# A change to a kernel

A Trainium2 kernel in raw Bass. Each change is traced through the code before it is run; then its result is given, and at the end why.

## The inputs

The reference program's inputs, by name, type and shape:

~~~text
x: float32 [8, 256, 128]
ctx_1024: float32 [8, 1601, 128]
mask_SxS2_fk0: float32 [256, 1601]
g_xattn: float32 [1]
g_ffn: float32 [1]
L0_xattn_Wq: float32 [128, 128]
L0_xattn_bq: float32 [128]
L0_xattn_Wk: float32 [128, 128]
L0_xattn_bk: float32 [128]
L0_xattn_Wv: float32 [128, 128]
L0_xattn_bv: float32 [128]
L0_xattn_Wo: float32 [128, 128]
L0_xattn_bo: float32 [128]
L0_ffn_W_fc: float32 [512, 128]
L0_ffn_b_fc: float32 [512]
L0_ffn_A_fc: float32 [16, 128]
L0_ffn_B_fc: float32 [512, 16]
L0_ffn_W_proj: float32 [128, 512]
L0_ffn_b_proj: float32 [128]
L0_ffn_A_proj: float32 [16, 512]
L0_ffn_B_proj: float32 [128, 16]
~~~

## The kernel

This version passes the check below. Parts that the changes do not touch are left out, as marked.

~~~python
import concourse.bass as bass
from concourse import mybir
from contextlib import ExitStack
def flamingo_block(nc, io):
    fp32, bf16, i32 = mybir.dt.float32, mybir.dt.bfloat16, mybir.dt.int32
    ALU = mybir.AluOpType
    ACT = mybir.ActivationFunctionType
    AX = mybir.AxisListType
    B, S, D = io["x"].shape
    KEYS = io["ctx_1024"].shape[1]
    F = io["L0_ffn_W_fc"].shape[0]
    RANK = io["L0_ffn_A_fc"].shape[0]
    P = 128
    NH, HD = 16, D // 16
    HG = 4
    G = NH // HG
    QT = S // P
    KT = -(-KEYS // P)
    TAIL = KEYS - (KT - 1) * P
    BANK = 512
    HALF = (KEYS + 1) // 2
    PARTS = 3
# ... lines 23 to 25 left out
    TR = TERMS * HD
    XR = 2 * PARTS
    KR = XR + TR
    FC = F // P
# ... lines 30 to 32 left out
    PLAIN_TOP = 1024.0
    EPS = 1e-5
    QMAX = 127.0
# ... lines 36 to 41 stand in the diff
    def settled(eng, sem_, value):
        eng.wait_ge(sem_, value)
        eng.sem_inc(passed, 1)
    def cuts(width):
        return [(a, min(a + BANK, width)) for a in range(0, width, BANK)]
    with ExitStack() as ctx:
        def sb(name, shape, dt):
            return ctx.enter_context(nc.sbuf_tensor(name, shape, dt))
        def sem(name):
            return ctx.enter_context(nc.semaphore(name))
        ps = ctx.enter_context(nc.psum_tensor("ps", [P, 8, BANK], fp32))
# ... lines 53 to 66 stand in the diff
        b_qk = sb("b_qk", [P, 3], fp32)
        bv_all = sb("bv_all", [P, D], fp32)
        w_o = sb("w_o", [P, G, D], fp32)
# ... lines 70 to 78 stand in the diff
        rng = sb("rng", [P, 4], fp32)
        stat_t = sb("stat_t", [PARTS, 1], fp32)
        stat_d = sb("stat_d", [PARTS, PARTS], fp32)
# ... lines 82 to 84 left out
        half_neg = sb("half_neg", [P, B * QT], fp32)
# ... lines 86 to 91 left out
        mx_res = sb("mx_res", [P, 2, HG * QT], fp32)
        mx_bf = sb("mx_bf", [P, 2, HG * QT, PARTS], bf16)
        w_fcT = sb("w_fcT", [P, F], fp32)
# ... lines 95 to 108 stand in the diff
        k_full = pt_flat[:, 0:2 * KEYS].rearrange("p (b k) -> p b k", b=2)
        qn = ot_flat[:, 0:TOK].rearrange("p (t d) -> p t d", d=D)
        qc = ot_flat[:, TOK:2 * TOK].rearrange("p (t d) -> p t d", d=D)
# ... lines 112 to 118 left out
        mT_res = k_op[:, m_off + 2 * KT * S:m_off + 4 * KT * S].bitcast(fp32)
        mask0 = v_in[:, :, :].rearrange("p t d -> p (t d)")[:, 0:KEYS]
        m0_off = m_off + 4 * KT * S
# ... lines 122 to 127 stand in the diff
        wf_b = v_op[:, 3, 0:4, :, :].rearrange("p t h c -> p (t h c)")
        wf_r = v_in[:, 0:4, :].rearrange("p t d -> p (t d)")
        wp_r = v_in[:, 4:8, :].rearrange("p t d -> p (t d)")
        inv_s = sb("inv_s", [P, 4], fp32)
        a_fc = sb("a_fc", [RANK, D], fp32)
        bl_fc = sb("bl_fc", [P, FC, RANK], fp32)
        a_pj = v_op[0:RANK, 0, 4:8, :, :].rearrange("p t h c -> p (t h c)")
# ... lines 135 to 146 stand in the diff
        passed = sem("passed")
        x_loaded = sem("x_loaded")
        proj_loaded = sem("proj_loaded")
        mask_loaded = sem("mask_loaded")
        ffn_loaded = sem("ffn_loaded")
        wo_loaded = sem("wo_loaded")
        consts = sem("consts")
# ... lines 154 to 160 left out
        xnT_sb = sem("xnT_sb")
# ... lines 162 to 166 left out
        mT_ps = sem("mT_ps")
        mT_sb = sem("mT_sb")
        mT_split = sem("mT_split")
        m0_split = sem("m0_split")
        ext_in = sem("ext_in")
        ext_flag = sem("ext_flag")
        ext_out = sem("ext_out")
        stat_ready = sem("stat_ready")
        stat_ps = sem("stat_ps")
        stat_diag = sem("stat_diag")
        stat_bc = sem("stat_bc")
        flag_ready = sem("flag_ready")
        wq_ready = sem("wq_ready")
# ... lines 180 to 182 left out
        weff_sb = sem("weff_sb")
        v_op_set = sem("v_op_set")
        ctx_loaded = [sem(f"ctx_loaded{p}") for p in range(2)]
        kv_stored = [sem(f"kv_stored{p}") for p in range(2)]
        ctxT_ps = sem("ctxT_ps")
# ... lines 188 to 191 left out
        v_ev = sem("v_ev")
        k_split = sem("k_split")
        kq_loaded = [sem(f"kq_loaded{g}") for g in range(G)]
        v_loaded = sem("v_loaded")
        v_op_ready = sem("v_op_ready")
# ... lines 197 to 202 left out
        s2_ready = sem("s2_ready")
        exp_done = sem("exp_done")
        pv_done = sem("pv_done")
# ... lines 206 to 217 stand in the diff
        h_sb = sem("h_sb")
        out_ps = sem("out_ps")
        out_ready = sem("out_ready")
        out_stored = [sem(f"out_stored{p}") for p in range(2)]
        block = ctx.enter_context(nc.Block())
        TT = (KT + 3) // 4
        CH = cuts(KEYS)
# ... lines 225 to 227 left out
        def _(sp):
            sp.dma_start(x_sb[:, :, :], io["x"].rearrange("b (t p) d -> p (b t) d", p=P)).then_inc(x_loaded, 16)
# ... lines 230 to 233 left out
            sp.dma_start(bv_all[:, :], io["L0_xattn_bv"].rearrange("(a d) -> a d", a=1).to_broadcast([P, D])).then_inc(proj_loaded, 16)
            sp.dma_start(mask_q[:, :, :], io["mask_SxS2_fk0"].rearrange("(t p) k -> p t k", p=P)).then_inc(mask_loaded, 16)
            sp.dma_start(mask0[:, :], io["mask_SxS2_fk0"][0:1, :].to_broadcast([P, KEYS])).then_inc(mask_loaded, 16)
            sp.wait_ge(wq_ready, 1)
            for j in range(HG):
                sp.dma_start(w_o[32 * j:32 * j + HD, :, :],
                             io["L0_xattn_Wo"].rearrange("(g j d) n -> j d g n", g=G, j=HG)[j]).then_inc(wo_loaded, 16)
            sp.dma_start(w_o[HD:HD + 1, 0, :], io["L0_xattn_bo"].rearrange("(a d) -> a d", a=1)).then_inc(wo_loaded, 16)
            sp.wait_ge(m0_split, 1)
            for a in range(PARTS):
                sp.dma_start(ext[PARTS + a:PARTS + a + 1, :], m0_hi[0:1, a * KEYS:(a + 1) * KEYS]).then_inc(ext_in, 16)
# ... lines 245 to 249 left out
            def load_ctx(b, p):
                full = (KT - 1) * P
                sp.dma_start(ctx_in[:, p, 0:KT - 1, :],
                             io["ctx_1024"][b, 0:full, :].rearrange("(t p) d -> p t d", p=P)).then_inc(ctx_loaded[p], 16)
                sp.dma_start(ctx_in[0:TAIL, p, KT - 1, :], io["ctx_1024"][b, full:KEYS, :]).then_inc(ctx_loaded[p], 16)
            def store_kv(b, p):
                for a in range(PARTS):
# ... lines 257 to 280 stand in the diff
                    sp.dma_start(kv_k[XR + HD * r0:XR + HD * (r0 + np_), g, :, :],
                                 k_scr[b, h0:h0 + HG, 0:np_, :, :].rearrange("h a d k -> (a d) h k")).then_inc(kq_loaded[g], 16)
                src = q_scr[h0:h0 + HG, :, :, bass.ds(b * S, S)].rearrange("h t d s -> (t d) h s")
                sp.dma_start(q1_op[XR:KR, g, :, :], src).then_inc(kq_loaded[g], 16)
                sp.dma_start(q2_op[XR:KR, g, :].rearrange("r (h s) -> r h s", h=HG), src).then_inc(kq_loaded[g], 16)
# ... lines 286 to 293 stand in the diff
                    if g == 0:
                        sp.wait_ge(v_op_ready, G * i)
                        load_v(i)
                    sp.wait_ge(o_done, G * i + g + 1)
                    load_unit(i, g)
            def store_out(b, p):
                sp.dma_start(io["out"][b].rearrange("(t p) d -> p t d", p=P), out_sb[:, p, :, :]).then_inc(out_stored[p], 16)
            with sp.Fori(0, B // 2) as i:
                for p in range(2):
                    sp.wait_ge(out_ready, QT * (2 * i + p + 1))
                    store_out(2 * i + p, p)
            for p in range(2):
                sp.wait_ge(out_stored[p], 16 * (B // 2 + 1))
        @block.gpsimd
        def _(pool):
            n = [0]
            def link(ins):
                n[0] += 1
                ins.then_inc(pool_chain, 1)
                pool.wait_ge(pool_chain, n[0])
# ... lines 314 to 317 left out
            nc.gpsimd.tensor_copy(identb[:, :], ident[:, :]).then_inc(consts, 1)
            link(nc.gpsimd.memset(sel[:, :], 0.0))
            nc.gpsimd.affine_select(out=sel[:, :].rearrange("p (j r) -> p j r", j=HG), in_=sel[:, :].rearrange("p (j r) -> p j r", j=HG),
                                    compare_op=ALU.not_equal, fill=1.0, base=-HD,
                                    pattern=[[-32, HG], [0, 32]], channel_multiplier=1).then_inc(consts, 1)
            link(nc.gpsimd.memset(ones_m[:, :], 0.0))
# ... lines 324 to 330 stand in the diff
            nc.gpsimd.tensor_tensor(ln_rstd[:, :], ln_var[:, :], half_neg[:, :], ALU.pow).then_inc(rstd_ready, 1)
            for t0, t1 in ((0, KT - 1), (KT - 1, KT)):
                rows = P if t0 == 0 else TAIL
# ... lines 334 to 337 left out
                link(nc.gpsimd.tensor_copy(maskT[0:rows, t0:t1, 0, :], full))
                link(nc.gpsimd.tensor_tensor(res, full, maskT[0:rows, t0:t1, 0, :], ALU.subtract))
# ... lines 340 to 346 stand in the diff
            def spread_v(b, g):
                src = v_in[:, :, HD * HG * g:HD * HG * (g + 1)].rearrange("p t (h d) -> p t h d", h=HG)
                nc.gpsimd.tensor_copy(v_op[:, g, 0:KT - 1, :, 0:HD], src[:, 0:KT - 1])
                nc.gpsimd.tensor_copy(v_op[0:TAIL, g, KT - 1, :, 0:HD], src[0:TAIL, KT - 1]).then_inc(v_op_ready, 1)
            def split_max(u, par):
                settled(pool, mx_ready, u + 1)
                nc.gpsimd.tensor_copy(mx_bf[:, par, :, 0], mx_neg[:, par, :]).then_inc(mx_split, 1)
                pool.wait_ge(mx_split, 4 * u + 1)
                nc.gpsimd.tensor_tensor(mx_res[:, par, :], mx_neg[:, par, :], mx_bf[:, par, :, 0], ALU.subtract).then_inc(mx_split, 1)
                settled(pool, mx_split, 4 * u + 2)
# ... lines 357 to 363 stand in the diff
                split_max(nxt, (g + 1) % 2)
                if g == G - 1:
# ... lines 366 to 371 left out
            with pool.Fori(0, B - 1) as i:
                for g in range(G):
# ... lines 374 to 387 stand in the diff
            act.dma_start(wp_in, io["L0_ffn_W_proj"]).then_inc(ffn_loaded, 16)
            act.dma_start(gates[:, 0:1], io["g_xattn"].rearrange("(a d) -> a d", a=1).to_broadcast([P, 1])).then_inc(ffn_loaded, 16)
            act.dma_start(gates[:, 1:2], io["g_ffn"].rearrange("(a d) -> a d", a=1).to_broadcast([P, 1])).then_inc(ffn_loaded, 16)
# ... lines 391 to 396 left out
            act.dma_start(b_pj[:, :], io["L0_ffn_b_proj"].rearrange("(a d) -> a d", a=1).to_broadcast([P, D])).then_inc(ffn_loaded, 16)
            act.wait_ge(ffn_loaded, 160)
            act.activation(tgates[:, :], gates[:, :], ACT.Tanh).then_inc(act_chain, 1)
# ... lines 400 to 402 left out
            nc.scalar.mul(blT_pj[:, :], bank(6)[0:RANK, 0:D], 2.0).then_inc(lora_sb, 1)
            for c in range(4):
                act.wait_ge(xnT_ps, c + 1)
                act.activation(xnT[:, c * BANK:(c + 1) * BANK], bank(c), ACT.Copy).then_inc(xnT_sb, 1)
# ... lines 407 to 414 left out
            for t in range(KT):
                r = key_rows(t)
                act.wait_ge(mT_ps, t + 1)
                act.activation(mT_full[0:r, t * S:(t + 1) * S], bank(4 + t % 2)[0:r, 0:S], ACT.Copy).then_inc(mT_sb, 1)
            act.wait_ge(weff_ps, 1)
            act.activation(w_fcT[:, :], bank(6), ACT.Copy).then_inc(weff_sb, 1)
            act.wait_ge(weff_ps, 2)
            act.activation(w_pjT[:, :, :].rearrange("p c d -> p (c d)"), bank(7), ACT.Copy).then_inc(weff_sb, 1)
# ... lines 423 to 425 left out
            with act.Fori(0, B // 2) as i:
                for p in range(2):
                    b = 2 * i + p
                    def take_ctx(c):
                        m = TT * b + c
                        lo, hi = CH[c]
                        act.wait_ge(v_ps, m + 1)
                        act.wait_ge(ctxT_ps, m + 1)
                        act.activation(ctxT[:, p, lo:hi], bank(c % 2)[:, 0:hi - lo], ACT.Copy).then_inc(ctxT_sb, 1)
                    def take_k(c):
                        m = TT * b + c
                        lo, hi = CH[c]
                        act.wait_ge(k_ps, m + 1)
                        act.activation(k_full[:, p, lo:hi], bank(2 + c % 2)[:, 0:hi - lo], ACT.Identity, bias=b_qk[:, 1:2])
                        act.activation(k_pool[:, p, 0, lo:hi], bank(2 + c % 2)[:, 0:hi - lo], ACT.Identity, bias=b_qk[:, 1:2]).then_inc(k_ev, 1)
                    act.wait_ge(k_split, b + 1)
                    act.wait_ge(kv_stored[p], 80 * (i + 1))
# ... lines 443 to 447 left out
            def take_max(u, g):
                act.wait_ge(mxT_ps, u + 1)
                act.activation(q2_op[0:PARTS, g, :], bank(6 + g % 2)[:, :].bitcast(bf16)[0:PARTS, :], ACT.Copy).then_inc(mxT_sb, 1)
            def unit(i, g, last):
                for t in range(KT):
                    step = KT * (G * i + g) + t
                    r = key_rows(t)
                    slot = (KT * g + t) % 4
                    for h in range(2):
# ... lines 457 to 459 left out
                        act.activation(pt[0:r, slot, h * BANK:(h + 1) * BANK], bank(4 + h)[0:r, :], ACT.Exp).then_inc(exp_done, 1)
# ... lines 461 to 463 left out
            with act.Fori(0, B - 1) as i:
                for g in range(G):
# ... lines 466 to 472 stand in the diff
                    act.wait_ge(xT2_ps, b + 1)
                    act.activation(x_nT[:, p, :], bank(3)[:, 0:S], ACT.Copy).then_inc(xT2_sb, 1)
                    for c in range(FC):
                        if c % 2 == 0:
                            act.wait_ge(h_ps, FC // 2 * b + c // 2 + 1)
# ... lines 478 to 480 left out
        def _(dve):
            n = [0]
            def link(ins):
                n[0] += 1
                ins.then_inc(dve_chain, 1)
# ... lines 486 to 492 stand in the diff
            dve.wait_ge(x_loaded, 16)
            link(nc.vector.reduce_sum(ln_sum[:, :], x_sb[:, :, :], AX.X))
            link(nc.vector.tensor_scalar(ln_mean[:, :], ln_sum[:, :], 1.0 / D, None, ALU.mult))
            link(nc.vector.tensor_tensor(qc[:, :, :], x_sb[:, :, :], bc(ln_mean[:, :]), ALU.subtract))
            link(nc.vector.tensor_tensor(qsq[:, :, :], qc[:, :, :], qc[:, :, :], ALU.mult))
            nc.vector.reduce_sum(ln_var[:, :], qsq[:, :, :], AX.X).then_inc(ln_ready, 1)
# ... lines 499 to 502 left out
            nc.vector.tensor_tensor(qn[:, :, :], qc[:, :, :], bc(ln_rstd[:, :]), ALU.mult).then_inc(xn_ready, 1)
# ... lines 504 to 506 left out
            nc.vector.tensor_tensor(m0_hi[0:1, 2 * KEYS:3 * KEYS], m0_res[0:1, :], m0_hi[0:1, KEYS:2 * KEYS], ALU.subtract).then_inc(m0_split, 1)
# ... lines 508 to 518 left out
            nc.vector.tensor_reduce(stat[:, 1:2], wp_in, AX.X, ALU.max, apply_absolute_value=True).then_inc(stat_ready, 1)
            dve.wait_ge(stat_ps, 1)
            link(nc.vector.reduce_max(stat_t[:, :], bank(5)[0:PARTS, 0:P], AX.X))
            nc.vector.tensor_scalar(stat_d[:, :], ident[0:PARTS, 0:PARTS], stat_t[:, 0:1], None, ALU.mult).then_inc(stat_diag, 1)
# ... lines 523 to 540 left out
            nc.vector.tensor_tensor(q_bf[:, 2, :], q_res[:, :], q_bf[:, 1, :], ALU.subtract).then_inc(q_split, 1)
            dve.wait_ge(ext_in, 48)
            dve.wait_ge(consts, 7)
            nc.vector.tensor_scalar(extf[:, :], ext[:, :], plain[0:XR, 0:1], None, ALU.mult).then_inc(ext_flag, 1)
# ... lines 545 to 548 left out
            with dve.Fori(0, B // 2) as i:
                for p in range(2):
                    b = 2 * i + p
                    dve.wait_ge(kv_stored[p], 80 * (i + 1))
                    for c in range(TT):
                        dve.wait_ge(v_ps, TT * b + c + 1 + 8)
                        tiles = min(4, KT - 4 * c)
                        rows = P if tiles == 4 else TAIL
                        nc.vector.tensor_tensor(v_out[0:rows, p, 4 * c:4 * c + tiles, :],
                                                bank(4 + c % 2)[0:rows, 0:tiles * D].rearrange("p (t d) -> p t d", d=D),
                                                bv_all[0:rows, :].unsqueeze(1).to_broadcast([rows, tiles, D]),
                                                ALU.add).then_inc(v_ev, 1)
                    dve.wait_ge(k_ev, TT * (b + 1) + 2)
                    nc.vector.tensor_tensor(k_res[:, :], k_full[:, p, :], k_pool[:, p, 0, :], ALU.subtract).then_inc(ksub, 1)
                    dve.wait_ge(ksub, 2 * b + 1)
                    nc.vector.tensor_copy(k_pool[:, p, 1, :], k_res[:, :]).then_inc(ksub, 1)
                    dve.wait_ge(ksub, 2 * b + 2)
                    nc.vector.tensor_tensor(k_pool[:, p, 2, :], k_res[:, :], k_pool[:, p, 1, :], ALU.subtract).then_inc(k_split, 1)
            def chunk(i, g, c):
                u = G * i + g
                qh, half = c // 2, c % 2
                lo = half * HALF
# ... lines 571 to 574 left out
                nc.vector.tensor_tensor_reduce(out=two[:, 0:width], in0=two[:, 0:width],
                                               in1=mask_q[:, qh % QT, lo:lo + width], scale=1.0, scalar=-3.4e38,
                                               op0=ALU.add, op1=ALU.max,
                                               accum_out=mx_part[:, g % 2, qh, half:half + 1]).then_inc(s1_done, 1)
                if c == CHUNKS - 1:
# ... lines 580 to 595 stand in the diff
                chunk(0, 1, c)
            with dve.Fori(0, B - 1) as i:
                for g in range(G):
# ... lines 599 to 639 stand in the diff
                for t in range(QT):
                    dve.wait_ge(out_ps, QT * b + t + 1)
                    nc.vector.scalar_tensor_tensor(out=out_sb[:, p, t, :], in0=bank(6 + t)[:, 0:D],
                                                   scalar=tgates[:, 1:2], in1=x_res[:, p, t, :],
# ... lines 644 to 650 stand in the diff
            pe.wait_ge(consts, 7)
            pe.wait_ge(ffn_loaded, 160)
            for c in range(FC):
                m = nc.tensor.transpose(bank(7)[0:RANK, c * P:(c + 1) * P], bl_fc[:, c, :], ident[:, :])
            m.then_inc(lora_ps, 1)
            nc.tensor.transpose(bank(6)[0:RANK, 0:P], bl_pj[:, :], ident[:, :]).then_inc(lora_ps, 1)
# ... lines 657 to 662 left out
            for c in range(4):
                pe.wait_ge(xnT_sb, c + 1)
                nc.tensor.matmul(bank(c), w_qkv[:, 0, :], xnT[:, c * BANK:(c + 1) * BANK], start=True, stop=True).then_inc(q_ps, 1)
# ... lines 666 to 675 left out
            nc.tensor.transpose(bank(5)[0:PARTS, 0:P], stat[:, :], ident[:, :]).then_inc(stat_ps, 1)
            pe.wait_ge(stat_diag, 1)
            nc.tensor.matmul(bank(5)[:, 0:PARTS], ones_f[:, :], stat_d[:, :], start=True, stop=True).then_inc(stat_ps, 1)
# ... lines 679 to 694 left out
            with pe.Fori(0, B // 2) as i:
                for p in range(2):
                    b = 2 * i + p
                    def turn(c):
                        pe.wait_ge(ctxT_sb, TT * b + c + 1)
# ... lines 700 to 702 left out
                        m.then_inc(ctxT_ps, 1)
                    def project(c):
                        n_ = TT * b + c
                        lo, hi = CH[c]
                        pe.wait_ge(ctxT_sb, n_ + 1 + 2)
                        pe.wait_ge(k_ev, n_ + 1)
                        nc.tensor.matmul(bank(2 + c % 2)[:, 0:hi - lo], w_qkv[:, 1, :], ctxT[:, p, lo:hi],
                                         start=True, stop=True).then_inc(k_ps, 1)
                        pe.wait_ge(v_ev, n_ + 1)
# ... lines 712 to 716 left out
                    pe.wait_ge(ctx_loaded[p], 32 * (i + 1))
# ... lines 718 to 723 left out
            def chunk(i, g, c):
                u = G * i + g
                slot = g % G
                qh, half = c // 2, c % 2
                h, qt = qh // QT, qh % QT
                lo = half * HALF
                width = min(HALF, KEYS - lo)
# ... lines 731 to 745 stand in the diff
                m.then_inc(mxT_ps, 1)
            def sweep2(i, g, t, arm):
                slot = g % G
# ... lines 749 to 752 left out
                for k in range(2):
# ... lines 754 to 756 left out
                    if arm == "general":
                        for a in range(PARTS):
                            nc.tensor.matmul(out.rearrange("p (h s) -> p h s", h=2), identb[0:r, 0:r],
# ... lines 760 to 766 stand in the diff
                        m = nc.tensor.matmul(out, ones_m[:, 0:r], q2_op[:, slot, 2 * k * S:(2 * k + 2) * S],
                                             start=False, stop=True)
                    m.then_inc(s2_ready, 1)
            def multiply_v(i, g, t):
                step = KT * (G * i + g) + t
                r = key_rows(t)
                if t == 0:
                    pe.wait_ge(v_op_ready, G * i + g + 1)
                pe.wait_ge(exp_done, 2 * step + 2)
                for h in range(HG):
                    m = nc.tensor.matmul(bank(6 + g % 2)[32 * h:32 * h + 32, 0:S], v_op[0:r, g, t, h, :],
# ... lines 778 to 783 stand in the diff
                    if t + 1 < KT:
# ... lines 785 to 792 stand in the diff
                            chunk(i, ahead, c % CHUNKS)
                    multiply_v(i, g, t)
            def either(body):
                with pe.If(general != 0):
# ... lines 797 to 828 stand in the diff
                    m = nc.tensor.matmul(bank(4 + c // 2)[:, (c % 2) * S:(c % 2 + 1) * S], w_fcT[:, c * P:(c + 1) * P],
                                         x_nT[:, p, :], start=True, stop=True)
                    if c % 2:
                        m.then_inc(h_ps, 1)
                for t in range(QT):
                    for c in range(FC):
                        pe.wait_ge(h_sb, FC * b + c + 1)
                        m = nc.tensor.matmul(bank(6 + t)[:, 0:D], hT[:, p, c, t * P:(t + 1) * P], w_pjT[:, c, :],
                                             start=(c == 0), stop=(c == FC - 1))
# ... lines 838 to 844 stand in the diff
        'L0_ffn_B_fc', 'L0_ffn_W_proj', 'L0_ffn_b_proj', 'L0_ffn_A_proj', 'L0_ffn_B_proj']
def kernel(**inputs):
# ... lines 847 to 852 left out
    for name in _INS:
        a = _np.ascontiguousarray(inputs[name])
        arrays[f"in_{name}"] = a
        io[name] = nc.dram_tensor(f"in_{name}", a.shape, _mybir.dt.from_np(a.dtype), kind="ExternalInput").ap()
    shape = arrays["in_x"].shape
    io["out"] = nc.dram_tensor("out_0", shape, _mybir.dt.float32, kind="ExternalOutput").ap()
# ... lines 859 to 861 left out
~~~

## The check

Each version is built for the chip and then run in the instruction-level simulator with its race detector on. The run must end, and the outputs must be finite and agree with the reference within bounds. A version can fail by a data race, a semaphore race, a deadlock, NaN or inf, wrong values, a read of memory that it has not written, or a refusal by the build. The simulator fills memory that was never written with NaN and refuses most reads of bytes that still belong to an earlier tile. The race detector takes semaphore waits and drains, with what follows from them, as order. Queue order serves between TensorE's matmuls and transposes, except in the row-tile case below; on another engine it does not order a compute instruction's write after an earlier compute instruction's read, whatever the distance. It also counts as data races, when nothing orders them, two engines on one PSUM bank and 32-partition quadrant, reads included; two matmuls from different row tiles of one tiling mode into one bank and quadrant; and two Pool instructions in which different Q7 cores both read or both write the same 16 partitions, the cores being counted from each operand's start partition. A wait on an engine's compute instruction covers its earlier compute instructions. Most reads of SBUF or PSUM bytes last written under another tensor's name are refused, padding included.

## Change 1, to the kernel above

~~~diff
--- before.py
+++ after.py
@@ -36,6 +36,8 @@
     MAGIC = 1.5 * 2.0 ** 23
     CHUNKS = 2 * QT * HG
     LEAD = 5
+    R_STEP, INV_STEP, Y_STEP = 2, 3, 7
+    LN_STEPS = (0, 2, 4, 6, 8, 12)
     MX_STEP = 10
     def key_rows(t):
         return P if t < KT - 1 else TAIL
@@ -53,14 +55,15 @@
         def bank(n):
             return ps[:, n, :]
         k_op = sb("k_op", [P, G * HG * KEYS], bf16)
-        q1_op = sb("q1_op", [KR, G, HG, S], bf16)
-        q2_op = sb("q2_op", [KR, G, HG * S], bf16)
+        q1_op = sb("q1_op", [P, G, HG, S], bf16)
+        q2_op = sb("q2_op", [P, G, HG * S], bf16)
         v_in = sb("v_in", [P, KT, D], fp32)
         v_op = sb("v_op", [P, G, KT, HG, 32], fp32)
         mask_q = sb("mask_q", [P, QT, KEYS], fp32)
         maskT = sb("maskT", [P, KT, PARTS, S], bf16)
-        x_sb = sb("x_sb", [P, B * QT, D], fp32)
-        ot = sb("ot", [P, B * G, S], fp32)
+        x_all = sb("x_all", [P, QT + B * QT, D], fp32)
+        x_sb = x_all[:, QT:, :]
+        work = sb("work", [P, B * G * S], fp32)
         pt = sb("pt", [P, 4, HG * S], fp32)
         junk = sb("junk", [P, HALF], fp32)
         w_qkv = sb("w_qkv", [P, 3, D], fp32)
@@ -70,9 +73,8 @@
         sel = sb("sel", [P, P], fp32)
         ident = sb("ident", [P, P], fp32)
         identb = sb("identb", [P, P], bf16)
-        ones_m = sb("ones_m", [KR, P], bf16)
+        ones_m = sb("ones_m", [P, P], bf16)
         ones_f = sb("ones_f", [PARTS, P], fp32)
-        ext = sb("ext", [XR, KEYS], bf16)
         gates = sb("gates", [P, 2], fp32)
         tgates = sb("tgates", [P, 2], fp32)
         stat = sb("stat", [P, PARTS], fp32)
@@ -95,14 +97,17 @@
         w_pjT = sb("w_pjT", [P, FC, D], fp32)
         b_fc = sb("b_fc", [P, FC], fp32)
         b_pj = sb("b_pj", [P, D], fp32)
-        l_sum = sb("l_sum", [P, 2, QT], fp32)
-        l_rstd = sb("l_rstd", [P, 2, QT], fp32)
+        l_sum = sb("l_sum", [P, QT], fp32)
+        l_mean = sb("l_mean", [P, QT], fp32)
+        l_var = sb("l_var", [P, QT], fp32)
+        l_rstd = sb("l_rstd", [P, QT], fp32)
         kv_k = k_op[:, :].rearrange("p (g h k) -> p g h k", g=G, h=HG)
-        k_pool = k_op[:, 0:2 * PARTS * KEYS].rearrange("p (b a k) -> p b a k", b=2, a=PARTS)
-        off = 2 * PARTS * KEYS + (2 * PARTS * KEYS) % 2
-        v_out = k_op[:, off:off + 4 * KT * D].bitcast(fp32).rearrange("p (b t d) -> p b t d", b=2, t=KT)
-        k_res = k_op[:, off + 4 * KT * D:off + 4 * KT * D + 2 * KEYS].bitcast(fp32)
-        ot_flat = ot[:, :, :].rearrange("p u s -> p (u s)")
+        off = 2 * HG * KEYS
+        k_pool = k_op[:, off:off + 2 * PARTS * KEYS].rearrange("p (b a k) -> p b a k", b=2, a=PARTS)
+        v_flat = v_op[:, :, :, :, :].rearrange("p g t h c -> p (g t h c)")
+        v_out = v_flat[:, 0:2 * KT * D].rearrange("p (b t d) -> p b t d", b=2, t=KT)
+        k_res = v_flat[:, 2 * KT * D:2 * KT * D + KEYS]
+        ot_flat = work[:, :]
         ctx_in = ot_flat[:, 0:2 * KT * D].rearrange("p (b t d) -> p b t d", b=2, t=KT)
         ctxT = ot_flat[:, 2 * KT * D:2 * KT * D + 2 * KEYS].rearrange("p (b k) -> p b k", b=2)
         pt_flat = pt[:, :, :].rearrange("p n s -> p (n s)")
@@ -122,6 +127,7 @@
         m0_hi = k_op[:, m0_off:m0_off + PARTS * KEYS]
         m0_res = q_res[:, 0:KEYS]
         extf = junk[:, :].bitcast(bf16)[0:XR, 0:KEYS]
+        ext = v_op[0:XR, 2, 4:KT, :, :].rearrange("p t h c -> p (t h c)").bitcast(bf16)[:, 0:KEYS]
         wf_in = v_op[:, 0, 0:4, :, :].rearrange("p t h c -> p (t h c)")
         wp_in = v_op[:, 1, 0:4, :, :].rearrange("p t h c -> p (t h c)")
         wf_a = v_op[:, 2, 0:4, :, :].rearrange("p t h c -> p (t h c)")
@@ -135,12 +141,19 @@
         bl_pj = sb("bl_pj", [P, RANK], fp32)
         blT_fc = v_op[0:RANK, 1, 4:8, :, :].rearrange("p t h c -> p (t h c)")
         blT_pj = sb("blT_pj", [RANK, D], fp32)
-        v_flat = v_op[:, :, :, :, :].rearrange("p g t h c -> p (g t h c)")
-        x_mid, x_res, x_c, x_n, out_sb = [
-            v_flat[:, k * 2 * QT * D:(k + 1) * 2 * QT * D].rearrange("p (b t d) -> p b t d", b=2, t=QT) for k in range(5)]
-        x_nT = v_flat[:, 10 * QT * D:12 * QT * D].rearrange("p (b s) -> p b s", b=2)
-        otn = pt_flat[:, 0:2 * G * S].rearrange("p (b g s) -> p b g s", b=2, g=G)
-        hT = pt_flat[:, 2 * G * S:2 * G * S + 2 * FC * S].rearrange("p (b c s) -> p b c s", b=2, c=FC)
+        out_sb = v_flat[:, 0:2 * QT * D].rearrange("p (b t d) -> p b t d", b=2, t=QT)
+        x_nT = v_flat[:, 2 * QT * D:4 * QT * D].rearrange("p (b s) -> p b s", b=2)
+        x_nS = v_flat[:, 4 * QT * D:6 * QT * D].rearrange("p (b t d) -> p b t d", b=2, t=QT)
+        x_res = v_flat[:, 6 * QT * D:8 * QT * D].rearrange("p (b t d) -> p b t d", b=2, t=QT)
+        hT = pt_flat[:, 0:2 * FC * S].rearrange("p (b c s) -> p b c s", b=2, c=FC)
+        o_raw = work[:, 0:2 * S].rearrange("p (b s) -> p b s", b=2)
+        o_inv = work[:, 2 * S:3 * S]
+        otn = work[:, 3 * S:3 * S + G * S].rearrange("p (g s) -> p g s", g=G)
+        w0 = 7 * S
+        x_c = work[:, w0:w0 + QT * D].rearrange("p (t d) -> p t d", t=QT)
+        x_q = work[:, w0 + QT * D:w0 + 2 * QT * D].rearrange("p (t d) -> p t d", t=QT)
+        w1 = w0 + 2 * QT * D
+        x_n = work[:, w1:w1 + (1 + B) * QT * D].rearrange("p (t d) -> p t d", d=D)
         k_scr = nc.dram_tensor("k_scr", [B, NH, PARTS, HD, KEYS], bf16, kind="Internal").ap()
         q_scr = nc.dram_tensor("q_scr", [NH, TERMS, HD, B * S], bf16, kind="Internal").ap()
         v_scr = nc.dram_tensor("v_scr", [B, KT, P, D], fp32, kind="Internal").ap()
@@ -206,12 +219,16 @@
         o_done = sem("o_done")
         r_ps = sem("r_ps")
         r_inv = sem("r_inv")
-        otn_sb = sem("otn_sb")
+        o_norm = sem("o_norm")
         y_ps = sem("y_ps")
         mid_ready = sem("mid_ready")
-        mid_sum = sem("mid_sum")
-        mid_rstd = sem("mid_rstd")
+        ln2 = sem("ln2")
+        var2 = sem("var2")
+        rstd2 = sem("rstd2")
         xn2_ready = sem("xn2_ready")
+        work_set = sem("work_set")
+        stage_ready = sem("stage_ready")
+        zeroed = sem("zeroed")
         xT2_ps = sem("xT2_ps")
         xT2_sb = sem("xT2_sb")
         h_ps = sem("h_ps")
@@ -257,24 +274,29 @@
                     sp.dma_start(k_scr[b, :, a, :, :], k_pool[:, p, a, :]).then_inc(kv_stored[p], 16)
                 sp.dma_start(v_scr[b, 0:KT - 1, :, :].rearrange("t p d -> p t d"), v_out[:, p, 0:KT - 1, :]).then_inc(kv_stored[p], 16)
                 sp.dma_start(v_scr[b, KT - 1, 0:TAIL, :], v_out[0:TAIL, p, KT - 1, :]).then_inc(kv_stored[p], 16)
-            sp.wait_ge(xnT_sb, 4)
             sp.wait_ge(q_ps, 4)
             load_ctx(0, 0)
             load_ctx(1, 1)
-            with sp.Fori(0, B // 2) as i:
+            def zero_rows(g):
+                sp.dma_start(kv_k[KR:P, g, :, :], zeros_src).then_inc(zeroed, 16)
+            zeros_src = q1_op[KR:P, :, :, :].rearrange("r g h s -> r (g h s)")[:, 0:KEYS].unsqueeze(1).to_broadcast([P - KR, HG, KEYS])
+            sp.wait_ge(ext_flag, 1)
+            def first_rows(g):
+                sp.dma_start(kv_k[0:XR, g, :, :], extf[:, :].unsqueeze(1).to_broadcast([XR, HG, KEYS])).then_inc(ext_out, 16)
+            for g in range(2):
+                zero_rows(g)
+                first_rows(g)
+            def leave(b, p):
+                sp.wait_ge(k_split, b + 1 + 2)
+                sp.wait_ge(v_ev, TT * (b + 1) + 2)
+                store_kv(b, p)
+            with sp.Fori(0, B // 2 - 1) as i:
                 for p in range(2):
-                    sp.wait_ge(k_split, 2 * i + p + 1 + 2)
-                    sp.wait_ge(v_ev, TT * (2 * i + p + 1) + 2)
-                    store_kv(2 * i + p, p)
-                    sp.wait_ge(ctxT_ps, TT * (2 * i + p + 1))
-                    nxt = (2 * i + p + 2) % B
-                    load_ctx(nxt, p)
+                    settled(sp, ctxT_ps, TT * (2 * i + p + 1))
+                    load_ctx(2 * i + p + 2, p)
+                    leave(2 * i + p, p)
             for p in range(2):
-                sp.wait_ge(kv_stored[p], 80 * (B // 2 + 1))
-                sp.wait_ge(ctx_loaded[p], 32 * (B // 2 + 1))
-            sp.wait_ge(ext_flag, 1)
-            for g in range(G):
-                sp.dma_start(kv_k[0:XR, g, :, :], extf[:, :].unsqueeze(1).to_broadcast([XR, HG, KEYS])).then_inc(ext_out, 16)
+                leave(B - 2 + p, p)
             def load_unit(b, g):
                 h0 = HG * g
                 for r0, np_ in ((0, 3), (3, 2), (5, 1)):
@@ -286,8 +308,15 @@
             def load_v(b):
                 sp.dma_start(v_in[:, 0:KT - 1, :], v_scr[b, 0:KT - 1, :, :].rearrange("t p d -> p t d")).then_inc(v_loaded, 16)
                 sp.dma_start(v_in[0:TAIL, KT - 1, :], v_scr[b, KT - 1, 0:TAIL, :]).then_inc(v_loaded, 16)
+            sp.wait_ge(kv_stored[0], 80 * 2)
+            load_unit(0, 0)
+            load_unit(0, 1)
             load_v(0)
-            for g in range(G):
+            for p in range(2):
+                sp.wait_ge(kv_stored[p], 80 * (B // 2 + 1))
+            for g in range(2, G):
+                zero_rows(g)
+                first_rows(g)
                 load_unit(0, g)
             with sp.Fori(1, B) as i:
                 for g in range(G):
@@ -324,7 +353,8 @@
             nc.gpsimd.memset(ones_m[0:PARTS, :], 1.0).then_inc(consts, 1)
             nc.gpsimd.memset(ones_f[:, :], 1.0).then_inc(consts, 1)
             nc.gpsimd.memset(ext[:, :], 1.0).then_inc(consts, 1)
-            nc.gpsimd.memset(q1_op[0:XR, :, :, :], 0.0).then_inc(consts, 1)
+            nc.gpsimd.memset(q1_op[:, :, :, :], 0.0).then_inc(consts, 1)
+            link(nc.gpsimd.memset(q2_op[:, :, :], 0.0))
             nc.gpsimd.memset(q2_op[0:XR, :, :], 1.0).then_inc(consts, 1)
             pool.wait_ge(ln_ready, 1)
             link(nc.gpsimd.tensor_scalar(ln_var[:, :], ln_var[:, :], 1.0 / D, EPS, ALU.mult, ALU.add))
@@ -340,7 +370,10 @@
                 nc.gpsimd.tensor_copy(maskT[0:rows, t0:t1, 1, :], res).then_inc(mT_split, 1)
                 pool.wait_ge(mT_split, 1 if t0 == 0 else 3)
                 nc.gpsimd.tensor_tensor(maskT[0:rows, t0:t1, 2, :], res, maskT[0:rows, t0:t1, 1, :], ALU.subtract).then_inc(mT_split, 1)
-            pool.wait_ge(weff_sb, 2)
+            for p in range(2):
+                pool.wait_ge(kv_stored[p], 80 * (B // 2 + 1))
+            nc.gpsimd.memset(x_all[:, 0:QT, :], 0.0).then_inc(work_set, 1)
+            nc.gpsimd.memset(work[:, 0:7 * S], 1.0).then_inc(work_set, 1)
             link(nc.gpsimd.memset(v_op[:, :, :, :, :], 0.0))
             nc.gpsimd.memset(v_op[:, :, :, :, HD:HD + 1], 1.0).then_inc(v_op_set, 1)
             pool.wait_ge(v_op_set, 1)
@@ -357,7 +390,20 @@
                 nc.gpsimd.tensor_copy(mx_bf[:, par, :, 1], mx_res[:, par, :]).then_inc(mx_split, 1)
                 pool.wait_ge(mx_split, 4 * u + 3)
                 nc.gpsimd.tensor_tensor(mx_bf[:, par, :, 2], mx_res[:, par, :], mx_bf[:, par, :, 1], ALU.subtract).then_inc(mx_split, 1)
+            def rstd(n_):
+                settled(pool, var2, n_ + 1)
+                nc.gpsimd.tensor_scalar(l_var[:, :], l_sum[:, :], 1.0 / D, EPS, ALU.mult, ALU.add).then_inc(rstd2, 1)
+                pool.wait_ge(rstd2, 2 * n_ + 1)
+                nc.gpsimd.tensor_tensor(l_rstd[:, :], l_var[:, :], half_neg[:, 0:QT], ALU.pow).then_inc(rstd2, 1)
             def unit(i, g, last):
+                u = G * i + g
+                slot = (g - 1) % G
+                if g == 1:
+                    pool.wait_ge(mid_ready, i + 1 + 1)
+                pool.wait_ge(r_inv, u + 1 + 1)
+                nc.gpsimd.tensor_tensor(otn[:, slot, :], o_raw[:, slot % 2, :], o_inv, ALU.mult).then_inc(o_norm, 1)
+                if g == 1:
+                    rstd(i)
                 if last and g == G - 1:
                     return
                 nxt = G * i + g + 1
@@ -374,14 +420,9 @@
                     unit(i, g, False)
             for g in range(G):
                 unit(B - 1, g, True)
-            def rstd(b, p):
-                settled(pool, mid_sum, b + 1)
-                nc.gpsimd.tensor_scalar(l_sum[:, p, :], l_sum[:, p, :], 1.0 / D, EPS, ALU.mult, ALU.add).then_inc(mid_rstd, 1)
-                pool.wait_ge(mid_rstd, 2 * b + 1)
-                nc.gpsimd.tensor_tensor(l_rstd[:, p, :], l_sum[:, p, :], half_neg[:, 0:QT], ALU.pow).then_inc(mid_rstd, 1)
-            with pool.Fori(0, B // 2) as i:
-                for p in range(2):
-                    rstd(2 * i + p, p)
+            pool.wait_ge(r_inv, B * G + 1 + 1)
+            nc.gpsimd.tensor_tensor(otn[:, G - 1, :], o_raw[:, (G - 1) % 2, :], o_inv, ALU.mult).then_inc(o_norm, 1)
+            rstd(B)
         @block.scalar
         def _(act):
             act.dma_start(wf_in.rearrange("p (c d) -> p c d", c=FC), io["L0_ffn_W_fc"].rearrange("(c p) d -> p c d", p=P)).then_inc(ffn_loaded, 16)
@@ -466,7 +507,7 @@
                     unit(i, g, False)
             for g in range(G):
                 unit(B - 1, g, True)
-            act.wait_ge(o_done, B * G + 4)
+            act.wait_ge(xn2_ready, B + 1 + 1)
             with act.Fori(0, B // 2) as i:
                 for p in range(2):
                     b = 2 * i + p
@@ -486,7 +527,8 @@
                 dve.wait_ge(dve_chain, n[0])
             nc.vector.memset(w_o[:, :, :], 0.0).then_inc(wq_ready, 1)
             for s_, d_ in ((ctxT_sb, 2), (k_ev, 2), (v_ps, 8), (v_ev, 2), (k_split, 2), (pv_done, 4), (o_done, 4),
-                           (kv_stored[0], 80), (kv_stored[1], 80), (out_stored[0], 16), (out_stored[1], 16), (otn_sb, 1)):
+                           (kv_stored[0], 80), (kv_stored[1], 80), (out_stored[0], 16), (out_stored[1], 16),
+                           (r_inv, 1), (o_norm, 1), (mid_ready, 1), (xn2_ready, 1)):
                 dve.sem_inc(s_, d_)
             def bc(ap):
                 return ap.unsqueeze(2).to_broadcast([P, B * QT, D])
@@ -580,16 +622,54 @@
                     dve.wait_ge(s1_done, pos + 1)
                     nc.vector.tensor_reduce(mx_neg[:, g % 2, :], mx_part[:, g % 2, :, :], AX.X, ALU.max,
                                             negate=True).then_inc(mx_ready, 1)
+            def invert(u, par):
+                dve.wait_ge(o_norm, u + 1)
+                dve.wait_ge(r_ps, u + 1)
+                nc.vector.reciprocal(o_inv, bank(6 + par)[:, S:2 * S]).then_inc(r_inv, 1)
+            def tiles(ap, n_):
+                return ap[:, QT * n_:QT * (n_ + 1), :] if isinstance(n_, int) else ap[:, bass.ds(QT * n_, QT), :]
+            def take_y(n_):
+                dve.wait_ge(y_ps, n_ + 1)
+                nc.vector.scalar_tensor_tensor(out=tiles(x_all, n_), in0=bank(7)[:, 0:QT * D].rearrange("p (t d) -> p t d", t=QT),
+                                               scalar=tgates[:, 0:1], in1=tiles(x_all, n_),
+                                               op0=ALU.mult, op1=ALU.add).then_inc(mid_ready, 1)
+            def norm_step(n_, k):
+                xm = tiles(x_all, n_)
+                if k == 0:
+                    settled(dve, mid_ready, n_ + 1 + 1)
+                    nc.vector.reduce_sum(l_mean[:, :], xm, AX.X).then_inc(ln2, 1)
+                elif k == 1:
+                    dve.wait_ge(ln2, 4 * n_ + 1)
+                    nc.vector.tensor_scalar(l_mean[:, :], l_mean[:, :], 1.0 / D, None, ALU.mult).then_inc(ln2, 1)
+                elif k == 2:
+                    dve.wait_ge(ln2, 4 * n_ + 2)
+                    nc.vector.tensor_tensor(x_c, xm, l_mean[:, :].unsqueeze(2).to_broadcast([P, QT, D]), ALU.subtract).then_inc(ln2, 1)
+                elif k == 3:
+                    dve.wait_ge(ln2, 4 * n_ + 3)
+                    nc.vector.tensor_tensor(x_q, x_c, x_c, ALU.mult).then_inc(ln2, 1)
+                elif k == 4:
+                    dve.wait_ge(ln2, 4 * n_ + 4)
+                    nc.vector.reduce_sum(l_sum[:, :], x_q, AX.X).then_inc(var2, 1)
+                else:
+                    dve.wait_ge(rstd2, 2 * n_ + 2)
+                    nc.vector.tensor_tensor(tiles(x_n, n_), x_c, l_rstd[:, :].unsqueeze(2).to_broadcast([P, QT, D]),
+                                            ALU.mult).then_inc(xn2_ready, 1)
             def unit(i, g, last):
+                u = G * i + g
                 for t in range(KT):
                     for c in range(chunk_pos(t + LEAD), chunk_pos(t + 1 + LEAD)):
                         ahead = g + 1 + c // CHUNKS
                         if not (last and ahead >= G):
                             chunk(i, ahead, c % CHUNKS)
-                u = G * i + g
+                    if t == INV_STEP:
+                        invert(u, (g - 1) % 2)
+                    if g == 0 and t == Y_STEP + 1:
+                        take_y(i)
+                    if g == 1 and t in LN_STEPS:
+                        norm_step(i, LN_STEPS.index(t))
                 dve.wait_ge(pv_done, KT * (u + 1) + 4)
-                nc.vector.tensor_copy(ot[:, bass.ds(u, 1), :] if not last else ot[:, u:u + 1, :],
-                                      bank(6 + g % 2)[:, 0:S].unsqueeze(1)).then_inc(o_done, 1)
+                dve.wait_ge(o_norm, u + 1)
+                nc.vector.tensor_copy(o_raw[:, g % 2, :], bank(6 + g % 2)[:, 0:S]).then_inc(o_done, 1)
             for c in range(CHUNKS):
                 chunk(0, 0, c)
             for c in range(chunk_pos(LEAD)):
@@ -599,41 +679,17 @@
                     unit(i, g, False)
             for g in range(G):
                 unit(B - 1, g, True)
-            e1 = sem("e1")
+            invert(B * G, 1)
+            take_y(B)
+            for k in range(len(LN_STEPS)):
+                norm_step(B, k)
             e2 = sem("e2")
-            dve.wait_ge(o_done, B * G + 4)
-            def attend(b, p):
-                for k in range(2):
-                    dve.wait_ge(r_ps, 2 * b + k + 1)
-                    inv = junk[:, 0:BANK]
-                    dve.wait_ge(otn_sb, 2 * b + k + 1)
-                    nc.vector.reciprocal(inv, bank(k)).then_inc(r_inv, 1)
-                    dve.wait_ge(r_inv, 2 * b + k + 1)
-                    nc.vector.tensor_tensor(otn[:, p, 2 * k:2 * k + 2, :],
-                                            ot[:, bass.ds(G * b + 2 * k, 2), :],
-                                            inv.rearrange("p (g s) -> p g s", g=2), ALU.mult).then_inc(otn_sb, 1)
-                dve.wait_ge(y_ps, b + 1)
-                nc.vector.scalar_tensor_tensor(out=x_mid[:, p, :, :], in0=bank(2)[:, 0:QT * D].rearrange("p (t d) -> p t d", t=QT),
-                                               scalar=tgates[:, 0:1], in1=x_sb[:, bass.ds(QT * b, QT), :],
-                                               op0=ALU.mult, op1=ALU.add).then_inc(mid_ready, 1)
-                dve.wait_ge(mid_ready, b + 1)
-                nc.vector.reduce_sum(l_sum[:, p, :], x_mid[:, p, :, :], AX.X).then_inc(e1, 1)
-                dve.wait_ge(e1, 4 * b + 1)
-                nc.vector.tensor_scalar(l_sum[:, p, :], l_sum[:, p, :], 1.0 / D, None, ALU.mult).then_inc(e1, 1)
-                dve.wait_ge(e1, 4 * b + 2)
-                nc.vector.tensor_tensor(x_c[:, p, :, :], x_mid[:, p, :, :],
-                                        l_sum[:, p, :].unsqueeze(2).to_broadcast([P, QT, D]), ALU.subtract).then_inc(e1, 1)
-                dve.wait_ge(e1, 4 * b + 3)
-                nc.vector.tensor_tensor(x_n[:, p, :, :], x_c[:, p, :, :], x_c[:, p, :, :], ALU.mult).then_inc(e1, 1)
-                dve.wait_ge(e1, 4 * b + 4)
-                nc.vector.reduce_sum(l_sum[:, p, :], x_n[:, p, :, :], AX.X).then_inc(mid_sum, 1)
+            def stage(b, p):
+                nc.vector.tensor_copy(x_nS[:, p, :, :], tiles(x_n, b + 1)).then_inc(stage_ready, 1)
                 nc.vector.scalar_tensor_tensor(out=x_res[:, p, :, :],
                                                in0=b_pj[:, :].unsqueeze(1).to_broadcast([P, QT, D]),
-                                               scalar=tgates[:, 1:2], in1=x_mid[:, p, :, :],
+                                               scalar=tgates[:, 1:2], in1=tiles(x_all, b + 1),
                                                op0=ALU.mult, op1=ALU.add).then_inc(e2, 1)
-                dve.wait_ge(mid_rstd, 2 * b + 2)
-                nc.vector.tensor_tensor(x_n[:, p, :, :], x_c[:, p, :, :],
-                                        l_rstd[:, p, :].unsqueeze(2).to_broadcast([P, QT, D]), ALU.mult).then_inc(xn2_ready, 1)
             def finish(b, p, i):
                 dve.wait_ge(e2, b + 1)
                 dve.wait_ge(out_stored[p], 16 * (i + 1))
@@ -644,7 +700,7 @@
                                                    op0=ALU.mult, op1=ALU.add).then_inc(out_ready, 1)
             with dve.Fori(0, B // 2) as i:
                 for p in range(2):
-                    attend(2 * i + p, p)
+                    stage(2 * i + p, p)
                     finish(2 * i + p, p, i)
         @block.tensor
         def _(pe):
@@ -731,15 +787,20 @@
                 pos = CHUNKS * u + c
                 if c == 0:
                     pe.wait_ge(kq_loaded[slot], 80 * (i + g // G + 1))
+                    if slot == 2:
+                        pe.wait_ge(ext_out, 64)
+                        pe.wait_ge(zeroed, 64)
                 if not (isinstance(i, int) and pos < 2):
                     pe.wait_ge(s1_done, pos - 1)
                 for k, (a, z) in enumerate(cuts(width)):
                     m = nc.tensor.matmul(ps[:, 2 * half + k, 0:z - a], q1_op[:, slot, h, qt * P:(qt + 1) * P],
-                                         kv_k[0:KR, slot, h, lo + a:lo + z], start=True, stop=True)
+                                         kv_k[:, slot, h, lo + a:lo + z], start=True, stop=True)
                 m.then_inc(s1_ready, 1)
-            def turn_max(u, slot):
+            def turn_max(u, slot, batch):
                 pe.wait_ge(mx_split, 4 * (u + 1))
-                pe.wait_ge(o_done, u + 3)
+                pe.wait_ge(r_inv, u + 1)
+                if slot == 1:
+                    pe.wait_ge(mid_ready, batch + 1 + 1)
                 rows = bank(6 + slot % 2)[:, :].bitcast(bf16)
                 for j in range(HG * QT):
                     m = nc.tensor.transpose(rows[0:PARTS, j * P:(j + 1) * P], mx_bf[:, slot % 2, j, :], identb[:, :])
@@ -760,7 +821,7 @@
                                              maskT[0:r, t, a, :].unsqueeze(1).to_broadcast([r, 2, S]),
                                              start=(a == 0), stop=False)
                     for h in range(2 * k, 2 * k + 2):
-                        m = nc.tensor.matmul(out[:, (h % 2) * S:(h % 2 + 1) * S], kv_k[0:KR, slot, h, t * P:t * P + r],
+                        m = nc.tensor.matmul(out[:, (h % 2) * S:(h % 2 + 1) * S], kv_k[:, slot, h, t * P:t * P + r],
                                              q2_op[:, slot, h * S:(h + 1) * S],
                                              start=(arm != "general"), stop=(arm != "general"))
                     if arm == "general":
@@ -778,6 +839,16 @@
                                          pt[0:r, (KT * g + t) % 4, h * S:(h + 1) * S],
                                          start=(t == 0), stop=(t == KT - 1))
                 m.then_inc(pv_done, 1)
+            def spread_sums(u, par):
+                pe.wait_ge(o_done, u + 4)
+                nc.tensor.matmul(bank(6 + par)[:, S:2 * S], sel[:, :], o_raw[:, par, :], start=True, stop=True).then_inc(r_ps, 1)
+            def project_o(n_):
+                pe.wait_ge(o_norm, G * n_ + 1 + 1)
+                for t in range(QT):
+                    for g in range(G):
+                        m = nc.tensor.matmul(bank(7)[:, t * D:(t + 1) * D], otn[:, g, t * P:(t + 1) * P], w_o[:, g, :],
+                                             start=(g == 0), stop=(g == G - 1))
+                m.then_inc(y_ps, 1)
             def unit(i, g, last, arm):
                 for t in range(KT):
                     final = last and g == G - 1
@@ -785,8 +856,12 @@
                         sweep2(i, g, t + 1, arm)
                     elif not final:
                         sweep2(i, g + 1, 0, arm)
+                    if t == R_STEP:
+                        spread_sums(G * i + g, (g - 1) % 2)
+                    if g == 0 and t == Y_STEP:
+                        project_o(i)
                     if t == MX_STEP and not final:
-                        turn_max(G * i + g + 1, (g + 1) % G)
+                        turn_max(G * i + g + 1, (g + 1) % G, i)
                     for c in range(chunk_pos(t + LEAD), chunk_pos(t + 1 + LEAD)):
                         ahead = g + 1 + c // CHUNKS
                         if not (last and ahead >= G):
@@ -797,32 +872,26 @@
                     body("general")
                 with pe.Else():
                     body("plain")
-            pe.wait_ge(ext_out, 64)
+            pe.wait_ge(ext_out, 32)
+            pe.wait_ge(zeroed, 32)
+            pe.wait_ge(wo_loaded, 80)
+            pe.wait_ge(work_set, 2)
             for c in range(CHUNKS):
                 chunk(0, 0, c)
             for c in range(chunk_pos(LEAD)):
                 chunk(0, 1, c)
-            turn_max(0, 0)
+            turn_max(0, 0, 0)
             either(lambda arm: sweep2(0, 0, 0, arm))
             with pe.Fori(0, B - 1) as i:
                 either(lambda arm: [unit(i, g, False, arm) for g in range(G)])
             either(lambda arm: [unit(B - 1, g, True, arm) for g in range(G)])
-            pe.wait_ge(o_done, B * G + 4)
-            pe.wait_ge(wo_loaded, 80)
-            def attend(b, p):
-                for k in range(2):
-                    nc.tensor.matmul(bank(k).rearrange("p (g s) -> p g s", g=2), sel[:, :], ot[:, bass.ds(G * b + 2 * k, 2), :],
-                                     start=True, stop=True).then_inc(r_ps, 1)
-                pe.wait_ge(otn_sb, 2 * b + 2 + 1)
+            spread_sums(B * G, 1)
+            pe.wait_ge(r_inv, B * G + 1 + 1)
+            project_o(B)
+            def ffn(b, p):
+                pe.wait_ge(stage_ready, b + 1)
                 for t in range(QT):
-                    for g in range(G):
-                        m = nc.tensor.matmul(bank(2)[:, t * D:(t + 1) * D], otn[:, p, g, t * P:(t + 1) * P], w_o[:, g, :],
-                                             start=(g == 0), stop=(g == G - 1))
-                m.then_inc(y_ps, 1)
-            def ffn(b, p):
-                pe.wait_ge(xn2_ready, b + 1)
-                for t in range(QT):
-                    m = nc.tensor.transpose(bank(3)[:, t * P:(t + 1) * P], x_n[:, p, t, :], ident[:, :])
+                    m = nc.tensor.transpose(bank(3)[:, t * P:(t + 1) * P], x_nS[:, p, t, :], ident[:, :])
                 m.then_inc(xT2_ps, 1)
                 pe.wait_ge(xT2_sb, b + 1)
                 for c in range(FC):
@@ -838,7 +907,6 @@
                     m.then_inc(out_ps, 1)
             with pe.Fori(0, B // 2) as i:
                 for p in range(2):
-                    attend(2 * i + p, p)
                     ffn(2 * i + p, p)
 _INS = ['x', 'ctx_1024', 'mask_SxS2_fk0', 'g_xattn', 'g_ffn', 'L0_xattn_Wq', 'L0_xattn_bq', 'L0_xattn_Wk', 'L0_xattn_bk',
         'L0_xattn_Wv', 'L0_xattn_bv', 'L0_xattn_Wo', 'L0_xattn_bo', 'L0_ffn_W_fc', 'L0_ffn_b_fc', 'L0_ffn_A_fc',
~~~

### Trace

1. Diff in order.
   - Constants R_STEP, INV_STEP, Y_STEP and LN_STEPS are added.
   - q1_op, q2_op and ones_m grow to P rows. x_all, with x_sb as a slice, and work replace x_sb and ot.
   - ext moves into v_op. k_pool moves to offset 8*KEYS of k_op. v_out and k_res move into v_op.
   - The tail buffers are recarved, with o_raw, o_inv, otn, x_c, x_q and x_n in work.
   - New semaphores are o_norm, ln2, var2, rstd2, work_set, stage_ready and zeroed.
   - SP gains zero_rows and an early first_rows, and its context loads are reordered.
   - Pool gets new memsets, the otn multiply and rstd. DVE gets invert, take_y and norm_step inside the units.
   - PE uses full-row operands, with spread_sums on bank 6 or 7 and project_o on bank 7. The last pass keeps only stage, ffn and finish.

2. Sizes. Four 512-column blocks of xnT give 2048 tokens. LN_STEPS reaches 12 and CH has TT pieces with one tail tile, which fits KT = 13, TT = 4, B = 8, S = 256 and D = 128. For KEYS take 1601; any value with 13 tiles behaves alike. k_pool spans 8*KEYS to 14*KEYS of 16*KEYS, so it fits. v_out takes v_flat 0:3328 and k_res 3328:4929 of 6656. work holds 8192, and x_n ends at 2304 + 9*256 = 4608. x_all has 18 tiles, and n = 8 uses 16:18.

3. Does ext collide with k_res? ext lies at fp32 offset 3840 and up, inside k_res. DVE reads ext for extf, then writes k_res after `dve.wait_ge(k_ev, TT * (b + 1) + 2)`. v_ev is seeded with 2, so project(2) waits for v_ev 3, the first v_out instruction, which covers the ext read. project(3) follows on PE, then act's k_ev. Ordered. Consts count seven: identb, sel, ones_m, ones_f, ext, q1, q2. The linked zeroing of q2_op precedes the seventh.

4. Do the new contraction rows hold numbers? kv_k rows 0:XR come from first_rows, XR:KR from load_unit and KR:P from zero_rows. q1_op and q2_op are cleared in full, and ones_m is cleared before its top rows are set. All 128 rows have writers.

5. Context loads: two before the loop, then i = 0..2 loads batches 2..7. ctx_loaded[p] reaches 128, which is the last PE wait 32*4. Each load in the loop follows `settled(sp, ctxT_ps, ...)`, so the input was already read. The dropped xnT_sb wait is implied by q_ps 4, since matmul 3 waits on xnT_sb 4. kv_stored ends at 80*5 = 400, as Pool and SP expect.

6. Unit 0. The PE prologue takes work_set 2. spread_sums(0,1) waits for o_done 4 (seed), reads o_raw[1] of ones and writes bank 7. invert waits for r_ps 1 and o_norm 1, and makes r_inv 2. Pool writes otn slot 3 and makes o_norm 2. project_o(0) waits for 2 and writes bank 7. take_y makes mid_ready 2. turn_max(1,1,0) waits for r_inv 2 and mid_ready 2 before writing bank 7. The PV sums of unit 0 use bank 6. In unit 1 the banks swap, and spread_sums waits for o_done 5, the copy of unit 0.

7. Could otn be overwritten early? Slot 0 is written at g = 1 after `pool.wait_ge(mid_ready, i + 1 + 1)`, after project_o(i). Middle trip u = 16: project_o(4) waits for o_norm 18, which is seed 1 plus 17. Last: spread_sums(32,1) waits for o_done 36, Pool waits for r_inv 34, project_o(8) for o_norm 34, and norm_step(8,0) for mid_ready 10. All are met exactly.

8. Is there a cycle in unit g = 1? Pool's rstd needs var2 from DVE at t = 8. PE blocks at t = 10 for mx_split. DVE needs PE chunks through t = 8, and before that r_ps and o_norm for invert at t = 3, to reach step k = 4, and then Pool runs rstd and split_max. DVE's k = 5 at t = 12 finds rstd2. No cycle closes. l_mean, x_c, l_sum and l_rstd are reused only after waits that cover the previous batch's reads.

9. The last pass. act waits for xn2_ready 10 = 1 + 9. Stage's DVE writes into v_op follow pv_done. x_nS[p] is reused after finish consumed out_ps of the earlier batch. Those waits hold.

10. Now `zeroed` and `ext_out`. SP issues zero_rows and first_rows for g = 0, 1 right after ext_flag, then the same for g = 2, 3 after `sp.wait_ge(kv_stored[p], 80 * (B // 2 + 1))`. PE has `pe.wait_ge(ext_out, 32)` and `pe.wait_ge(zeroed, 32)`. Must the first two DMAs be complete before the third is issued? kv_stored counts only the k and v stores, and load_unit increments kq_loaded. No printed SP wait names zeroed or ext_out. The third and fourth DMAs also do not wait for PE to pass 32, and PE reaches those waits only after its own projection loop, close to the last stores.

11. So 32 can be made of DMA 1 and DMA 3, or of parts of several. The Trainium skill's DMA page says that completion is not FIFO per issuing engine, and that two DMAs in flight on one semaphore can satisfy a wait before the earlier one has landed. Being on one SP queue therefore does not by itself settle these two waits. The old single wait for the full total 64 did not have this ambiguity. The later wait for 64 at slot 2 is the full total and is sound, but slots 0 and 1 are read before it.

12. A second place: zero_rows(0..1) covers k_op columns 0:8*KEYS, rows KR:P. mT_res is 13312 - 6656 elements wide inside a block that, with m0_hi, needs 18115 of 25616, so it starts low enough to overlap. Pool reads the mask data for maskT, and SP waits only for ext_flag. Whether an earlier DVE wait covers mT_split, and where q_bf lies, stands in left-out lines, so this stays open. The early load_unit(0, 0) follows kv_stored[0] 160; later increments of that semaphore come only after act and DVE passed 160, so this wait is unambiguous.

13. Weighing. Bank sharing, seeds, counts and full-row operands hold. The printed fault is the partial wait at 32 on two semaphores that four unordered DMAs each increment. It is present on every schedule as missing order. The possible k_op overlap is second and rests on unseen lines. The forecast is a semaphore race at the PE waits on ext_out and zeroed, with some doubt about whether the detector takes the long kv_stored interval as order.

Verdict before the run: it fails with a semaphore race (chance of passing: 33 in 100).

### Result

The version failed with a semaphore race.

~~~text
SemaphoreRace: SP (I-222) increments semaphore 176:zeroed from 32 to 48 and is not ordered after PE (I-2996)'s wait for it >= 32, which can be met by SP (I-86) (incremented it to 16), SP (I-88) (incremented it to 32) and also by SP (I-88) (incremented it to 32) and this update: on hardware the wait may pass after either.
~~~

## Trying a fix

Steps 10 and 11 found it: I-2996 is PE's `pe.wait_ge(zeroed, 32)`, I-86 and I-88 are `zero_rows` for groups 0 and 1, and I-222 is group 2's unordered increment to 48. `ext_out` has the same slip; SP must await both 32s before group 2.

~~~diff
--- before.py
+++ after.py
@@ -315,4 +315,6 @@
             for p in range(2):
                 sp.wait_ge(kv_stored[p], 80 * (B // 2 + 1))
+            sp.wait_ge(zeroed, 32)
+            sp.wait_ge(ext_out, 32)
             for g in range(2, G):
                 zero_rows(g)
~~~

Increments past 32 now follow the increments PE counted, on both semaphores, so its waits can be met in only one way. SP waits only on DMAs it has already issued, so no cycle arises, and totals stay at 64. The main risk is a second fault that the first hid, such as `zero_rows` for groups 0 and 1 overwriting mask staging in `k_op`, whose guards rest on left-out lines. Chance of passing: 77 in 100.

The patched version passed the check.

The run confirms the cause: with SP waiting for 32 on both semaphores, the check passes; the patched version was not run on a chip. The patch cures the fault. It gives up only the freedom to issue the late pairs while an early one is unfinished. No run tested the `ext_out` line alone. The forecast's mask-staging risk was a guess at left-out lines, and no such fault showed.

## Why change 1 failed

The deciding rule: a later increment is safe if it is ordered after the wait, or after the increments that the wait counted. It races when it is ordered after neither and can stand in for one of those, so that the wait can be met in two ways. The original kernel was protected because PE waited once for `ext_out` at its full 64, so no increment could come later; `zeroed` did not exist.

Harm on a chip is not run and unclear. The Trainium skill's DMA page warns about in-flight DMAs that share a semaphore. It also makes each engine's increment land after that engine's earlier writes. The third zeroing is issued after the stores' full `kv_stored` counts; if those stores used all 16 engines, the first zeroing had probably landed. That sits against the message's "on hardware the wait may pass after either".

The trace in hindsight. The trace's forecast of a semaphore race was right. Steps 10 and 11 decided it.

Step 12 is false in "SP waits only for ext_flag": SP has also passed `sp.wait_ge(m0_split, 1)` and `sp.wait_ge(q_ps, 4)` by then. Its overlap doubt rests on `m_off`, which is left out. With `m_off` at 7500, within the 25616 - 18115 = 7501 that the block leaves and even, as the fp32 view needs, `mT_res` would start at 14156, beyond 8*1601 = 12808, so overlap of that view is not shown. The patched version keeps this layout and the early zeroing, and the simulator raised nothing.

Step 2 takes the shapes (KEYS 1601, B 8, D 128) that the inputs list. Its sums hold for those values.

To carry over. When a group of DMAs on one semaphore is split into an early and a late part, check every wait for a partial total: the late increments must be ordered after that wait or after the increments it counted, or each part needs its own semaphore waited to its full count.
